# A change to a kernel

A Trainium2 kernel in raw Bass. Each change is traced through the code before it is run; then its result is given, and at the end why.

## The kernel

This version passes the check below. Parts that the changes do not touch are left out, as marked.

~~~python
from contextlib import ExitStack
import numpy as np
import concourse.bass as bass
from concourse import mybir
F32 = mybir.dt.float32
BF16 = mybir.dt.bfloat16
F32R = mybir.dt.float32r
ALU = mybir.AluOpType
ACT = mybir.ActivationFunctionType
AX = mybir.AxisListType
P = 128
B, S, D, H = 32, 64, 128, 16
PAIRS = B // 2
DK0 = D // H
DK1 = 64
HD = H * DK1
J = H // 2
HALF = H * S // 2
QSCALE = 0.5 * float(DK1) ** -0.5
EPS0, EPS1 = 1e-5, 1e-6
BIG = -1e30
SLOT = 16
FIRST = 4
RING = 6
# ... lines 25 to 31 stand in the diff
    return np.stack(halves, axis=1).transpose(0, 1, 4, 2, 3, 5).reshape(B * S, H * S)
def constants():
    p = np.arange(P)
    c = {
# ... lines 36 to 41 stand in the diff
        "power": np.full((P, 1), -0.5),
        "eps0": np.full((P, 1), EPS0),
        "eps1": np.full((P, 1), EPS1),
    }
    return np.concatenate([c[k].astype(np.float32) for k in CONST], axis=1)
def bass_two_blocks(nc, consts, columns, x, xT, ctxn, ctxT, fs, Wq1, Wk1, Wv1, Wq2, Wk2, Wv2, fc1T, fc2T,
                    vecs, fc1b, wq, wk, wv, wo, bq, bk, bv, out):
    with ExitStack() as stack:
        def sb(name, shape, dt=F32):
            return stack.enter_context(nc.sbuf_tensor(name, shape, dt))
        def ps(name, banks=1):
            return stack.enter_context(nc.psum_tensor(name, [P, banks * HALF], F32))
        def sem(name):
            return stack.enter_context(nc.semaphore(name))
        cst = sb("cst", [P, sum(CONST.values())])
        at, cut = {}, 0
        for k, w in CONST.items():
            at[k] = cst[:, cut:cut + w]
            cut += w
        ident = at["ident"]
# ... lines 62 to 68 left out
        wq_sb, wk_sb = sb("wq_sb", [P, HD]), sb("wk_sb", [P, HD])
        wv_sb, wo_sb = sb("wv_sb", [P, HD]), sb("wo_sb", [P, J, D])
        VEC = ("ln1_g", "ln1_b", "ln2_g", "ln2_b", "ln3_g", "ln3_b", "ln_g", "ln_b", "bo", "fc2_b")
        vec_sb = sb("vec_sb", [P, len(VEC), D])
        vec = {n: vec_sb[:, k, :] for k, n in enumerate(VEC)}
        fc1b_sb = sb("fc1b_sb", [P, 1])
        bq_sb, bk_sb, bv_sb = (sb(n, [P, J]) for n in ("bq_sb", "bk_sb", "bv_sb"))
        bq8 = sb("bq8", [P, J])
        obias = sb("obias", [P, D])
        xTs, cTs = sb("xTs", [P, PAIRS * P]), sb("cTs", [P, PAIRS * P])
        xs, cs = sb("xs", [P, PAIRS, D]), sb("cs", [P, PAIRS, D])
        am0, m0s = sb("am0", [P, PAIRS]), sb("m0s", [P, PAIRS])
# ... lines 81 to 88 stand in the diff
            a = Chain()
            a.J, a.EE = ps(name + "_J"), ps(name + "_E", 2)
            a.E, a.X = a.EE[:, 0:HALF], a.EE[:, HALF:2 * HALF]
            a.qk = sb(name + "_qk", [P, 2, P])
            a.kblk = sb(name + "_kblk", [P, H // 2, P])
            a.q0 = sb(name + "_q0", [P, 2, H])
            a.nz = sb(name + "_nz", [P, P], BF16)
            a.off = sb(name + "_off", [P, 2, S], mybir.dt.uint8)
            a.mx = sb(name + "_mx", [P, H])
            a.S = sb(name + "_S", [P, H * S])
            a.V = [sb(name + f"_V{k}", [P, 2, J, 2, SLOT]) for k in range(2)]
            a.PT = sb(name + "_PT", [P, H * S])
            a.zT = sb(name + "_zT", [P, 2, P])
            a.rd = sb(name + "_rd", [P, H])
            a.y, a.zn = a.X[:, 2 * P:3 * P], a.X[:, 3 * P:4 * P]
# ... lines 104 to 120 left out
            a.s_zts = sem(name + "_zts")
# ... lines 122 to 124 left out
        def norm(name, y, g, b, eps):
            l = Chain()
            l.y = y
            l.st = sb(name + "_st", [P, 6])
            l.mv = sb(name + "_mv", [P, 2])
            l.ve = sb(name + "_ve", [P, 1])
            l.rstd = sb(name + "_rstd", [P, 1])
            l.xh = sb(name + "_xh", [P, D])
            l.xg = sb(name + "_xg", [P, D])
            l.g, l.b, l.eps = vec[g], vec[b], eps
            l.s_y, l.s_st, l.s_rstd, l.s_xh, l.s_xg, l.s_out = (
                sem(name + "_" + s) for s in ("y", "st", "rstd", "xh", "xg", "out"))
            return l
        x1 = [sb(f"x1_{k}", [P, D]) for k in range(RING)]
        h2 = [sb(f"h2_{k}", [P, D]) for k in range(RING)]
        x2 = sb("x2", [P, D])
        osb = [sb(f"osb{k}", [P, D]) for k in range(2)]
        A, Bc = attention("A"), attention("B")
# ... lines 143 to 149 stand in the diff
        s_am, s_cm, s_xt, s_xts = (sem(n) for n in ("s_am", "s_cm", "s_xt", "s_xts"))
        s_f1, s_f1s, s_f2, s_f2s, s_f3, s_ffn = (sem(n) for n in ("s_f1", "s_f1s", "s_f2", "s_f2s", "s_f3", "s_ffn"))
        C = Chain()
        C.EE = ps("C_E", 2)
        f = [sb(f"f{k}", [P, H * S]) for k in range(2)]
        cT_hi, cT_lo = ([sb(f"{n}{k}", [P, FIRST * P], F32R) for k in range(2)] for n in ("cT_hi", "cT_lo"))
        wk_hi, wk_lo, wv_hi, wv_lo = (sb(n, [P, HD], F32R) for n in ("wk_hi", "wk_lo", "wv_hi", "wv_lo"))
# ... lines 157 to 179 stand in the diff
            return (Bc.E, Bc.X)[m] if n >= FIRST else own[0].E[m]
        C.s_fl = [sem(f"C_fl{k}") for k in range(2)]
        C.s_k = sem("C_k")
        C.s_chi, C.s_clo, C.s_whi, C.s_wlo = (sem("C_" + n) for n in ("chi", "clo", "whi", "wlo"))
        C.s_ks = sem("C_ks")
        C.s_v = sem("C_v")
        C.s_vs = sem("C_vs")
        C.s_x3t = sem("C_x3t")
        C.s_x3ts = sem("C_x3ts")
        C.s_x3r = sem("C_x3r")
        C.s_q = sem("C_q")
        C.s_qs = sem("C_qs")
        C.s_e = sem("C_e")
        C.s_s = sem("C_s")
        C.s_max = sem("C_max")
        C.s_sub = sem("C_sub")
        C.s_p = sem("C_p")
        C.s_den = sem("C_den")
        C.s_rd = sem("C_rd")
        C.s_nrm = sem("C_nrm")
        C.s_pt = sem("C_pt")
        C.s_pts = sem("C_pts")
        C.s_zt = sem("C_zt")
        C.s_zts = sem("C_zts")
        C.s_o = sem("C_o")
# ... lines 205 to 207 left out
        def run(steps):
            for chain, step, n in PLAN:
                fn = steps.get(chain + "." + step)
# ... lines 211 to 216 left out
        def _(sp):
# ... lines 218 to 235 left out
            sp.dma_start(iota[:], columns.to_broadcast([P, S])).then_inc(w_columns, 16)
            sp.dma_start(wk_sb[:], wk).then_inc(w_keys, 16)
# ... lines 238 to 241 left out
            sp.dma_start(wv_sb[:], wv).then_inc(w_values, 16)
            load_xs(0, 0, FIRST)
            sp.dma_start(vec_sb[:], vecs.rearrange("(o v) d -> o v d", o=1).to_broadcast([P, len(VEC), D])
                         ).then_inc(w_vecs, 16)
            load_cT(1, FIRST, PAIRS)
# ... lines 247 to 251 left out
            sp.dma_start(wo_sb[:], wo.rearrange("(j p) d -> p j d", p=P)).then_inc(w_out, 16)
            sp.dma_start(bv_sb[:], bv).then_inc(w_out, 16)
            sp.dma_start(wq_sb[:], wq).then_inc(w_queries, 16)
            load_xT(1, FIRST, PAIRS)
            load_xs(1, FIRST, PAIRS)
            load_cs(1, FIRST, PAIRS)
            load_f(0)
            load_f(1)
            def next_f(n):
                if n + 2 < PAIRS:
                    load_f(n + 2)
            def store(n):
                sp.wait_ge(L4.s_out, n + 1)
                sp.dma_start(out[n * P:(n + 1) * P, :], osb[n % 2][:]).then_inc(s_st[n % 2], 16)
            run({"C.loadf": next_f, "C.store": store})
            for k in range(2):
                sp.wait_ge(s_st[k], 16 * PAIRS // 2)
        @block.tensor
        def _(pe):
            mm, tr = nc.tensor.matmul, nc.tensor.transpose
            def idle_products(to, count):
                for _ in range(count):
                    last = mm(to, blank[:, 0:P], blank[:], start=True, stop=True)
                return last
            def warm_first(n):
                if n >= WARM:
                    return
                idle_products(Bc.X[:, :], 2).then_inc(warmed, 1)
# ... lines 280 to 295 stand in the diff
                    if a is A:
                        if n in (1, FIRST):
                            pe.wait_ge(s_xT[n // FIRST], 16)
                        if n:
                            pe.wait_ge(A.s_v, n)
                            pe.wait_ge(A.s_cut, 2 * n)
                        xq = xkv = cols(xTs, n)
                    else:
# ... lines 304 to 307 left out
                    mm(a.J[:, 0:P], wqk[0][:], xq, start=True, stop=True)
                    mm(a.J[:, P:2 * P], wqk[1][:], xkv, start=True, stop=True).then_inc(a.s_qkv, 1)
                return step
            def e0(a, wv1):
                def step(n):
                    pe.wait_ge(a.s_q0, n + 1)
                    xkv = cols(xTs, n) if a is A else xc[:, 1]
                    for b in range(2):
                        for r in range(2):
                            mm(a.J[S * r:S * r + S, 2 * P + S * b:2 * P + S * b + S], xkv[:, S * b:S * b + S],
                               wv1[:, S * r:S * r + S], start=True, stop=True)
                    for b in range(2):
                        last = mm(a.J[S * b:S * b + S, 0:H], a.qk[:, 1, S * b:S * b + S], a.q0[:, b], start=True,
                                  stop=True)
                    last.then_inc(a.s_e0, 1)
                return step
            def cnt(a):
                def step(n):
                    pe.wait_ge(a.s_nz, n + 1)
                    if n == 0:
                        pe.wait_ge(ready, 2)
                    for b in range(2):
                        mm(a.J[:, H + H * b:2 * H + H * b], ofb[:, b:b + 1].to_broadcast([P, P]), a.nz[:, 0:P:DK0],
                           start=True, stop=True)
                    mm(a.J[:, 3 * H:3 * H + 2], a.nz[:], ofb[:], start=True, stop=True).then_inc(a.s_cnt, 1)
                return step
            def energy(a, l, causal):
                def step(n):
                    pe.wait_ge(a.s_kblk, n + 1)
                    if a is Bc and n == 0:
                        pe.wait_ge(warmed, WARM)
                    if n:
                        pe.wait_ge(l.s_xh, n)
                    if a is A and n >= 2 * FIRST:
                        pe.wait_ge(C.s_ks, 2 * n + 2)
                    if a is Bc and n >= FIRST:
                        pe.wait_ge(C.s_vs, 2 * n + 2)
                    for hf, bank in enumerate((a.E, a.X)):
                        r = slice(S * hf, S * hf + S)
                        for b in range(2):
                            last = mm(bank[S * b:S * b + S, :], a.qk[r, 0, S * b:S * b + S],
                                      a.kblk[r, :, S * b:S * b + S], start=True, stop=not causal,
                                      skip_group_check=True)
                    if causal:
                        for hf, bank in enumerate((a.E, a.X)):
                            r = slice(S * hf, S * hf + S)
                            for b in range(2):
                                last = mm(bank[S * b:S * b + S, :], eye64[r, :],
                                          later[r, :].unsqueeze(1).to_broadcast([S, 8, S]),
                                          start=False, stop=True, skip_group_check=True)
                    last.then_inc(a.s_e, 1)
                return step
            def pt(a, hf):
                def step(n):
                    pe.wait_ge(a.s_p, 2 * n + 1 + hf)
                    bank = (a.E, a.X)[hf]
                    for j in range(4):
                        last = tr(bank[:, j * P:(j + 1) * P], a.S[:, (4 * hf + j) * P:(4 * hf + j + 1) * P], ident)
                    last.then_inc(a.s_pt, 1)
                return step
            def pv(a, hf):
                def step(n):
# ... lines 370 to 372 left out
                    for j in range(4 * hf, 4 * hf + 4):
                        for b in range(2):
                            q = 32 * (j % 4)
                            c = (j // 4) * P + S * b
                            last = mm(a.E[q:q + 32, c:c + S],
                                      a.V[n % 2][:, b, j].rearrange("p a c -> p (a c)"),
                                      a.PT[:, j * P + S * b:j * P + S * b + S], start=True, stop=True)
                    last.then_inc(a.s_zt, 1)
                return step
            def z(a):
                def step(n):
                    pe.wait_ge(a.s_zts, n + 1)
                    for c in range(2):
                        last = tr(a.X[:, c * P:(c + 1) * P], a.zT[:, c], ident)
                    last.then_inc(a.s_z, 1)
                return step
            def b_tr(n):
                pe.wait_ge(s_cm, n + 1)
                if n:
                    pe.wait_ge(Bc.s_v, n)
                    pe.wait_ge(Bc.s_cut, 2 * n)
                if n > 1:
                    pe.wait_ge(L3.s_xh, n - 1)
                tr(Bc.J[:, 0:P], x1[n % RING][:], ident)
                tr(Bc.J[:, P:2 * P], cm[:], ident).then_inc(s_xt, 1)
            def f1(n):
                pe.wait_ge(L2.s_out, n + 1)
                pe.wait_ge(Bc.s_v, min(n + 2, PAIRS))
                pe.wait_ge(Bc.s_cut, 2 * min(n + 2, PAIRS))
                tr(Bc.J[:, 0:P], x2[:], ident).then_inc(s_f1, 1)
            def f2(n):
# ... lines 404 to 406 left out
                mm(Bc.J[:, P:2 * P], W["fc1T"][:], x2T[:], start=True, stop=True).then_inc(s_f2, 1)
            def f3(n):
                pe.wait_ge(s_f2s, n + 1)
                mm(Bc.J[:, 2 * P:3 * P], hT[:], W["fc2T"][:], start=True, stop=True).then_inc(s_f3, 1)
            def c_k(g):
                def step(n):
# ... lines 413 to 417 left out
                    elif n == FIRST:
                        pe.wait_ge(C.s_vs, 1 + g)
                    elif n < 2 * FIRST:
                        pe.wait_ge(C.s_ks, 2 * n - 1 + g)
                    else:
                        pe.wait_ge(L1.s_xh, n)
                    hi, lo = (w[:, j * P:(j + 1) * P] for w in (wk_hi, wk_lo))
                    chi, clo = cT_hi[group % 2], cT_lo[group % 2]
                    to = key_bank(n, g)
                    mm(to, hi, chi[:], start=True, stop=False)
                    mm(to, lo, chi[:], start=False, stop=False)
                    mm(to, hi, clo[:], start=False, stop=True).then_inc(C.s_k, 1)
                return step
            def c_v(m):
                def step(n):
                    if n == 0:
                        pe.wait_ge(C.s_ks, 2 * FIRST - 1 + m)
                    elif n == 1:
                        pe.wait_ge(C.s_ks, 4 * FIRST - 1 + m)
                    elif n < FIRST:
                        pe.wait_ge(C.s_vs, 2 * n - 1 + m)
                    else:
                        pe.wait_ge(L2.s_xh, n)
                    if n == 0:
                        pe.wait_ge(C.s_wlo, 2)
                    chi, clo = (c[n // FIRST % 2][:, n % FIRST * P:(n % FIRST + 1) * P] for c in (cT_hi, cT_lo))
                    hi, lo = (w[:, m * HALF:(m + 1) * HALF] for w in (wv_hi, wv_lo))
                    to = value_bank(n, m)
                    mm(to, chi, hi, start=True, stop=False)
                    mm(to, chi, lo, start=False, stop=False)
                    mm(to, clo, hi, start=False, stop=True).then_inc(C.s_v, 1)
                return step
            def c_x3t(n):
                pe.wait_ge(L3.s_out, n + 1)
                if n == 0:
                    pe.wait_ge(C.s_vs, 2 * FIRST)
                elif n <= SPLIT:
# ... lines 455 to 462 stand in the diff
                    pe.wait_ge(C.s_x3ts, n + 1)
# ... lines 464 to 470 stand in the diff
                        last = mm(place(n).E[g][:, j * P:(j + 1) * P], wq_sb[:, c:c + P], place(n).x3T[:], start=True, stop=True)
                    last.then_inc(C.s_q, 1)
                return step
            def c_e(n):
                pe.wait_ge(C.s_qs, 2 * n + 2)
                if before(n) >= 0:
                    pe.wait_ge(C.s_zts, 2 * before(n) + 2)
                o = place(n)
                pe.wait_ge(C.s_ks, 2 * FIRST * (n // FIRST) + 2 * FIRST)
                keys = kT[n // FIRST % 2][:, :, n % FIRST * P:(n % FIRST + 1) * P]
                for j in range(J):
                    for hl in range(2):
                        r = slice(DK1 * hl, DK1 * hl + DK1)
                        for b in range(2):
                            last = mm(o.E[b][S * (hl ^ b):S * (hl ^ b) + S, j * S:(j + 1) * S], o.qT[r, j, S * b:S * b + S],
                                      keys[r, j, S * b:S * b + S], start=True, stop=True)
                last.then_inc(C.s_e, 1)
            def c_pt(g):
                def step(n):
                    pe.wait_ge(C.s_nrm, 2 * n + 1 + g)
                    if n < SPLIT:
# ... lines 492 to 494 left out
                    if n == SPLIT:
                        pe.wait_ge(L4.s_y, n)
                    for j in range(4):
                        c = (4 * g + j) * P
                        last = tr(place(n).E[g][:, j * P:(j + 1) * P], place(n).P[:, c:c + P], ident)
                    last.then_inc(C.s_pt, 1)
                return step
            def c_zt(n):
                pe.wait_ge(C.s_pts, 2 * n + 2)
                pe.wait_ge(C.s_vs, 2 * n + 2)
                o = place(n)
                for j in range(J):
                    for hl in range(2):
                        for b in range(2):
                            r, v, c = slice(S * b, S * b + S), (2 * j + hl) * DK1, j * P + S * (hl ^ b)
                            last = mm(o.E[b][DK1 * hl:DK1 * hl + DK1, j * S:(j + 1) * S], V[n % FIRST][r, v:v + DK1],
                                      o.PT[r, c:c + S], start=True, stop=True)
                last.then_inc(C.s_zt, 1)
            def c_o(n):
                pe.wait_ge(C.s_zts, 2 * n + 2)
                if n < SPLIT:
                    pe.wait_ge(C.s_s, 2 * n + 4)
                for j in range(J):
                    last = mm(place(n).E[0][:, 0:D], place(n).zT[:, j].rearrange("p b c -> p (b c)"), wo_sb[:, j],
                              start=(j == 0), stop=(j == J - 1))
                last.then_inc(C.s_o, 1)
            steps = {"K.warm": warm_first, "L.warm": warm_last, "B.tr": b_tr, "B.f1": f1, "B.f2": f2, "B.f3": f3, "C.x3t": c_x3t, "C.e": c_e, "C.zt": c_zt, "C.o": c_o, "C.bvo": bvo,
# ... lines 522 to 528 left out
            pe.wait_ge(blank_ready, 1)
# ... lines 530 to 533 left out
        def _(act):
            def qk(a):
                def step(n):
# ... lines 537 to 539 left out
                    act.copy(a.qk[:].rearrange("p a c -> p (a c)"), a.J[:, 0:2 * P]).then_inc(a.s_qk, 1)
# ... lines 541 to 547 left out
            def pts(a, hf):
                def step(n):
                    act.wait_ge(a.s_pt, 2 * n + 1 + hf)
                    act.copy(a.PT[:, hf * HALF:(hf + 1) * HALF], (a.E, a.X)[hf][:, :]).then_inc(a.s_pts, 1)
                return step
            def zts(a):
                def step(n):
                    act.wait_ge(a.s_zt, 2 * n + 2)
                    act.copy(a.zT[:].rearrange("p a c -> p (a c)"), a.E[:, 0:2 * P]).then_inc(a.s_zts, 1)
# ... lines 557 to 564 left out
            def xts(n):
                act.wait_ge(s_xt, n + 1)
                if n:
                    act.wait_ge(Bc.s_e0, n)
                act.copy(xc[:].rearrange("p a c -> p (a c)"), Bc.J[:, 0:2 * P]).then_inc(s_xts, 1)
            def f1s(n):
                act.wait_ge(s_f1, n + 1)
                act.copy(x2T[:], Bc.J[:, 0:P]).then_inc(s_f1s, 1)
            def f2s(n):
# ... lines 574 to 576 left out
                act.activation(hT[:], Bc.J[:, P:2 * P], ACT.Relu, bias=fc1b_sb[:, 0:1]).then_inc(s_f2s, 1)
            def whi(n):
# ... lines 579 to 581 left out
                act.copy(wk_hi[:], wk_sb[:]).then_inc(C.s_whi, 1)
            def wvhi(n):
# ... lines 584 to 586 left out
                act.copy(wv_hi[:], wv_sb[:]).then_inc(C.s_whi, 1)
# ... lines 588 to 604 left out
            def vs(m):
                def step(n):
# ... lines 607 to 609 left out
                    act.copy(V[n % FIRST][:, m * HALF:(m + 1) * HALF], value_bank(n, m)).then_inc(C.s_vs, 1)
                return step
            def c_zts(r):
                def step(n):
# ... lines 614 to 616 left out
                    act.copy(place(n).zT[:, :, r], place(n).E[r].rearrange("p (j c) -> p j c", c=S)).then_inc(C.s_zts, 1)
                return step
            def x3ts(n):
                act.wait_ge(C.s_x3t, n + 1)
                act.copy(place(n).x3T[:], place(n).E[1][:, 0:P]).then_inc(C.s_x3ts, 1)
            def qs(g):
                def step(n):
                    act.wait_ge(C.s_q, 2 * n + 1 + g)
                    if n == 0:
                        act.wait_ge(bq_ready, 1)
                    for j in range(4):
                        last = act.activation(place(n).qT[:, 4 * g + j], place(n).E[g][:, j * P:(j + 1) * P], ACT.Identity,
                                              bias=bq8[:, 4 * g + j:4 * g + j + 1], scale=QSCALE)
                    last.then_inc(C.s_qs, 1)
# ... lines 631 to 637 left out
            def c_pts(g):
                def step(n):
# ... lines 640 to 642 left out
                    act.copy(place(n).PT[:, g * HALF:(g + 1) * HALF], place(n).E[g]).then_inc(C.s_pts, 1)
                return step
            steps = {"B.cm": b_cm, "B.xts": xts, "B.f1s": f1s, "B.f2s": f2s, "C.x3ts": x3ts, "C.whi": whi, "C.wvhi": wvhi,
                     "C.chi": chi}
            for nm, a in (("A", A), ("B", Bc)):
                steps |= {nm + ".qk": qk(a), nm + ".exp_0": exp(a, 0), nm + ".exp_1": exp(a, 1),
                          nm + ".pts_0": pts(a, 0), nm + ".pts_1": pts(a, 1), nm + ".zts": zts(a)}
            for g in range(2):
                steps |= {f"C.ks_{g}": ks(g), f"C.vs_{g}": vs(g), f"C.zts_{g}": c_zts(g), f"C.qs_{g}": qs(g),
                          f"C.exp_{g}": c_exp(g), f"C.pts_{g}": c_pts(g)}
            run(steps)
        @block.vector
        def _(dve):
            tt, ts = dve.tensor_tensor, dve.tensor_scalar
            dve.memset(blank[:], 0.0).then_inc(blank_ready, 1)
            for a in (A, Bc):
# ... lines 659 to 662 left out
            dve.tensor_copy(ofb[:], at["bsel"]).then_inc(ready, 1)
            ts(later[:], iota[:], at["trow"], BIG, ALU.is_gt, ALU.mult)
            ts(eye64[:], iota[:], at["trow"], None, ALU.is_equal).then_inc(ready, 1)
            def wlo(n):
# ... lines 667 to 669 left out
                tt(wk_lo[:], wk_sb[:], wk_hi[:], ALU.subtract).then_inc(C.s_wlo, 1)
            def wvlo(n):
                if n:
                    return
                dve.wait_ge(C.s_whi, 2)
                tt(wv_lo[:], wv_sb[:], wv_hi[:], ALU.subtract).then_inc(C.s_wlo, 1)
            def c_obias(n):
                if n:
                    return
                dve.wait_ge(w_keys, 16 * 3)
# ... lines 680 to 686 stand in the diff
                if n in (0, FIRST):
                    dve.wait_ge(s_xs[n // FIRST], 16)
                dve.tensor_reduce(am0[:, n:n + FIRST], xs[:, n:n + FIRST], AX.X, ALU.max, apply_absolute_value=True
                                  ).then_inc(s_m0, 1)
                dve.wait_ge(s_m0, 2 * (n // FIRST) + 1)
                ts(m0s[:, n:n + FIRST], am0[:, n:n + FIRST], 0.0, None, ALU.is_gt).then_inc(s_m0, 1)
            def q0(a):
                def step(n):
                    dve.wait_ge(a.s_qk, n + 1)
                    first = a.J[:, 0:P].rearrange("p (b s) -> p b s", b=2)[:, :, 0:1]
                    tt(a.q0[:], at["hmask"].unsqueeze(1).to_broadcast([P, 2, H]), first.to_broadcast([P, 2, H]),
                       ALU.mult).then_inc(a.s_q0, 1)
                return step
            def nz(a):
                def step(n):
                    dve.wait_ge(a.s_e0, n + 1)
                    ts(a.nz[:].rearrange("p (h k) -> p h k", k=DK0),
                       a.J[:, 0:H].unsqueeze(2).to_broadcast([P, H, DK0]), 0.0, None, ALU.not_equal).then_inc(a.s_nz, 1)
                return step
            def cutk(a):
                def step(n):
                    dve.wait_ge(a.s_cnt, n + 1)
                    k = a.qk[:, 1].rearrange("p (b t) -> p b t", b=2)
                    tt(a.off[:], iota[:].unsqueeze(1).to_broadcast([P, 2, S]),
                       a.J[:, 3 * H:3 * H + 2].unsqueeze(2).to_broadcast([P, 2, S]), ALU.is_ge).then_inc(a.s_cut, 1)
                    dve.wait_ge(a.s_cut, 2 * n + 1)
                    k0 = a.J[:, P:2 * P].rearrange("p (b t) -> p b t", b=2)[:, :, 0:1]
                    dve.copy_predicated(k[:, :, 1:S], a.off[:, :, 1:S], k0.to_broadcast([P, 2, S - 1])
                                        ).then_inc(a.s_cut, 1)
                return step
            def v(a):
                def step(n):
# ... lines 719 to 722 left out
                    tt(t[:, :, :, DK0], a.J[:, H:3 * H].rearrange("p (q r) -> p q r", r=2),
                       at["own"].unsqueeze(1).to_broadcast([P, H, 2]), ALU.is_gt).then_inc(a.s_vk, 1)
                    dve.wait_ge(a.s_vk, n + 1)
                    tt(t[:, :, :, 0:DK0],
                       a.J[:, 2 * P:3 * P].rearrange("p (q k) -> p q k", k=DK0).unsqueeze(2).to_broadcast([P, H, 2, DK0]),
                       t[:, :, :, DK0:DK0 + 1].to_broadcast([P, H, 2, DK0]), ALU.mult).then_inc(a.s_v, 1)
                return step
            def maximum(a, hf):
                def step(n):
                    dve.wait_ge(a.s_e, n + 1)
                    m = a.mx[:, 8 * hf:8 * hf + 8]
                    dve.tensor_reduce(m, heads((a.E, a.X)[hf][:, :]), AX.X, ALU.max).then_inc(a.s_max, 1)
                return step
            def sub(a, hf):
                def step(n):
                    m = a.mx[:, 8 * hf:8 * hf + 8]
                    dve.wait_ge(a.s_max, 2 * n + 1 + hf)
                    tt(heads(a.S[:, hf * HALF:(hf + 1) * HALF]), heads((a.E, a.X)[hf][:, :]),
                       m.unsqueeze(2).to_broadcast([P, 8, S]), ALU.subtract).then_inc(a.s_sub, 1)
                return step
            def zn(a):
                def step(n):
                    dve.wait_ge(a.s_z, n + 1)
                    zv = a.X[:, 0:2 * P].rearrange("p (h c) -> p h c", c=SLOT)
                    m = m0s[:, n:n + 1] if a is A else m1[n % 2][:, 0:1]
                    dve.reciprocal(a.rd[:], zv[:, :, DK0]).then_inc(a.s_zn, 1)
                    if a is A:
                        dve.wait_ge(s_m0, 2 * (n // FIRST) + 2)
                    dve.wait_ge(a.s_zn, 2 * n + 1)
                    dve.scalar_tensor_tensor(a.zn.rearrange("p (h k) -> p h k", k=DK0), zv[:, :, 0:DK0], m,
                                             a.rd[:].unsqueeze(2).to_broadcast([P, H, DK0]),
                                             ALU.mult, ALU.mult).then_inc(a.s_zn, 1)
                return step
            def y(a, l):
                def step(n):
                    dve.wait_ge(a.s_zn, 2 * n + 2)
                    tt(l.y, a.zn, xs[:, n] if a is A else x1[n % RING][:], ALU.add).then_inc(l.s_y, 1)
                return step
            def stats(l):
                def step(n):
                    dve.wait_ge(l.s_y, n + 1)
                    dve.bn_stats(l.st[:], l.y).then_inc(l.s_st, 1)
                    dve.wait_ge(l.s_st, 2 * n + 1)
                    if n:
                        dve.wait_ge(l.s_rstd, 2 * n)
                    dve.bn_aggr(l.mv[:], l.st[:]).then_inc(l.s_st, 1)
                return step
            def xh(l):
                def step(n):
# ... lines 772 to 782 stand in the diff
                dve.tensor_reduce(am1[:], x1[n % RING][:], AX.X, ALU.max, apply_absolute_value=True).then_inc(s_am, 1)
                dve.wait_ge(s_am, 2 * n + 1)
                ts(m1[n % 2][:], am1[:], 0.0, None, ALU.is_gt).then_inc(s_am, 1)
            def b_y3(n):
                dve.wait_ge(s_f3, n + 1)
                if n == 0:
                    dve.wait_ge(w_vecs, 16)
                tt(ffn, Bc.J[:, 2 * P:3 * P], vec["fc2_b"], ALU.add).then_inc(s_ffn, 1)
                dve.wait_ge(s_ffn, n + 1)
                dve.scalar_tensor_tensor(L3.y, ffn, m0s[:, n:n + 1], x2[:], ALU.mult, ALU.add
                                         ).then_inc(L3.s_y, 1)
            def fadd(g):
                def step(n):
# ... lines 796 to 801 left out
                    e = place(n).EE[:].rearrange("p (b j t) -> p j b t", b=2, t=S)[:, 4 * g:4 * g + 4]
                    tt(sc.rearrange("p (j b t) -> p j b t", b=2, t=S),
                       f[n % 2][:, g * HALF:(g + 1) * HALF].rearrange("p (j b t) -> p j b t", b=2, t=S), e, ALU.add
                       ).then_inc(C.s_s, 1)
                return step
            def c_max(g):
                def step(n):
                    sc = place(n).S[:, g * HALF:(g + 1) * HALF]
                    dve.wait_ge(C.s_s, 2 * n + 1 + g)
                    dve.tensor_reduce(place(n).mx[:, 8 * g:8 * g + 8], heads(sc), AX.X, ALU.max).then_inc(C.s_max, 1)
                return step
            def den(g):
                def step(n):
                    dve.wait_ge(C.s_p, 2 * n + 1 + g)
                    d = place(n).den[:, 8 * g:8 * g + 8]
                    dve.tensor_reduce(d, heads(place(n).P[:, g * HALF:(g + 1) * HALF]), AX.X, ALU.add).then_inc(C.s_den, 1)
# ... lines 818 to 820 left out
            def c_y(n):
                dve.wait_ge(C.s_o, n + 1)
                dve.wait_ge(C.s_x3r, n + 1)
                if n:
                    dve.wait_ge(L4.s_xh, n)
                tt(L4.y, place(n).E[0][:, 0:D], x3r[:], ALU.add).then_inc(L4.s_y, 1)
            steps = {"A.m0": m0, "B.am": b_am, "B.y3": b_y3, "C.y": c_y, "C.obias": c_obias, "C.wlo": wlo, "C.wvlo": wvlo,
# ... lines 828 to 838 left out
        def _(pool):
            tt, ts = pool.tensor_tensor, pool.tensor_scalar
            def kblk(a):
                def step(n):
                    pool.wait_ge(a.s_cut, 2 * n + 2)
                    tt(a.kblk[:], a.qk[:, 1].unsqueeze(1).to_broadcast([P, 8, P]),
                       at["rmask"].unsqueeze(2).to_broadcast([P, 8, P]), ALU.mult).then_inc(a.s_kblk, 1)
                return step
            def rstd(l):
                def step(n):
                    pool.wait_ge(l.s_st, 2 * n + 2)
                    tt(l.ve[:], l.mv[:, 1:2], at[l.eps], ALU.add).then_inc(l.s_rstd, 1)
                    pool.wait_ge(l.s_rstd, 2 * n + 1)
                    tt(l.rstd[:], l.ve[:], at["power"], ALU.pow).then_inc(l.s_rstd, 1)
                return step
            def gb(l, out_of, *free, stored=False):
                def step(n):
                    if n == 0:
                        pool.wait_ge(w_vecs, 16)
                    pool.wait_ge(l.s_xh, n + 1)
                    if n:
                        pool.wait_ge(l.s_out, n)
                    tt(l.xg[:], l.xh[:], l.g, ALU.mult).then_inc(l.s_xg, 1)
# ... lines 862 to 865 left out
                    if stored and n > 1:
                        pool.wait_ge(s_st[n % 2], 16 * (n // 2))
                    tt(out_of(n), l.xg[:], l.b, ALU.add).then_inc(l.s_out, 1)
                return step
            def x3c(n):
                pool.wait_ge(L3.s_out, n + 1)
                if n:
                    pool.wait_ge(L4.s_y, n)
# ... lines 874 to 879 stand in the diff
                pool.wait_ge(C.s_chi, n // FIRST + 1)
                k = n // FIRST % 2
                tt(cT_lo[k][:], cTs[:, n * P:(n + FIRST) * P], cT_hi[k][:], ALU.subtract).then_inc(C.s_clo, 1)
            def c_sub(g):
                def step(n):
                    pool.wait_ge(C.s_max, 2 * n + 1 + g)
                    v = heads(place(n).S[:, g * HALF:(g + 1) * HALF])
                    tt(v, v, place(n).mx[:, 8 * g:8 * g + 8].unsqueeze(2).to_broadcast([P, 8, S]),
                       ALU.subtract).then_inc(C.s_sub, 1)
                return step
            def nrm(g):
                def step(n):
                    pool.wait_ge(C.s_rd, 2 * n + 1 + g)
                    pr = heads(place(n).P[:, g * HALF:(g + 1) * HALF])
# ... lines 894 to 900 stand in the diff
                     "B.3gb": gb(L3, lambda n: h2[n % RING][:], (C.s_x3r, 1, RING), (C.s_x3t, 1, RING)),
                     "C.gb": gb(L4, lambda n: osb[n % 2][:], stored=True)}
            for k, l in (("A.", L1), ("B.", L2), ("B.3", L3), ("C.", L4)):
                steps[k + "rstd"] = rstd(l)
            pool.wait_ge(w_self, 16 * 5)
            run(steps)
PLAN = """
K.warm#0 A.qkv#0 K.warm#1 A.qk#0 A.q0#0 A.e0#0 A.nz#0 A.cnt#0 C.whi#0 K.warm#2 A.cut#0 A.v#0 C.chi#0 K.warm#3
A.kblk#0 K.warm#4 C.wlo#0 A.qkv#1 C.clo#0 C.wvhi#0 A.e#0 C.k_0#0 A.qk#1 A.max_0#0 A.max_1#0 C.k_1#0 C.ks_0#0
A.q0#1 A.sub_0#0 A.e0#1 C.ks_1#0 A.sub_1#0 C.k_0#1 A.exp_0#0 A.nz#1 A.exp_1#0 A.cnt#1 A.pt_0#0 A.cut#1
A.pt_1#0 A.pts_0#0 A.v#1 C.k_1#1 A.kblk#1 A.pts_1#0 A.m0#0 C.ks_0#1 A.pv_0#0 A.pv_1#0 C.wvlo#0 A.qkv#2 A.zts#0
C.ks_1#1 A.z#0 C.k_0#2 C.chi#4 A.zn#0 C.k_1#2 A.y#0 C.ks_0#2 A.st#0 C.ks_1#2 C.k_0#3 A.rstd#0 C.k_1#3 C.ks_0#3
A.xh#0 A.gb#0 A.e#1 C.ks_1#3 C.clo#4 B.am#0 C.v_0#0 A.max_0#1 B.cm#0 A.qk#2 A.max_1#1 C.v_1#0 C.vs_0#0 A.q0#2
A.sub_0#1 B.tr#0 A.e0#2 B.xts#0 A.sub_1#1 A.exp_0#1 B.qkv#0 A.nz#2 A.exp_1#1 A.cnt#2 A.pt_0#1 A.v#2 B.qk#0
A.pt_1#1 A.pts_0#1 B.q0#0 C.k_0#4 A.cut#2 A.pts_1#1 A.kblk#2 C.vs_1#0 A.pv_0#1 A.pv_1#1 B.e0#0 A.zts#1
C.ks_0#4 A.z#1 C.k_1#4 A.zn#1 C.k_0#5 A.y#1 C.ks_1#4 A.st#1 A.qkv#3 C.ks_0#5 B.nz#0 C.k_1#5 A.rstd#1 C.k_0#6
A.xh#1 C.ks_1#5 A.gb#1 B.cnt#0 A.e#2 B.cut#0 B.v#0 B.kblk#0 B.am#1 K.warm#5 A.qk#3 C.k_1#6 A.max_0#2 B.cm#1
C.ks_0#6 A.q0#3 B.tr#1 A.sub_0#2 A.e0#3 B.xts#1 A.max_1#2 C.ks_1#6 B.e#0 A.nz#3 A.exp_0#2 A.sub_1#2 A.cnt#3
B.qkv#1 B.max_0#0 A.exp_1#2 A.pt_0#2 B.max_1#0 B.qk#1 A.pt_1#2 A.pts_0#2 B.sub_0#0 C.k_0#7 A.pts_1#2 B.sub_1#0
B.exp_0#0 A.pv_0#2 A.pv_1#2 B.q0#1 A.v#3 B.e0#1 A.zts#2 A.cut#3 B.exp_1#0 A.z#2 B.pt_0#0 A.kblk#3 A.zn#2
B.pt_1#0 B.pts_0#0 B.nz#1 C.k_1#7 A.y#2 B.pts_1#0 A.st#2 B.cnt#1 C.ks_0#7 B.pv_0#0 B.cut#1 B.pv_1#0 A.rstd#2
C.v_0#1 B.v#1 B.zts#0 C.ks_1#7 B.kblk#1 A.xh#2 B.z#0 C.vs_0#1 A.e#3 B.zn#0 B.y#0 B.st#0 A.qkv#4 A.max_0#3
B.rstd#0 C.v_1#1 A.max_1#3 C.v_0#2 C.vs_1#1 B.xh#0 A.sub_0#3 A.qk#4 B.gb#0 B.e#1 C.vs_0#2 A.q0#4 A.sub_1#3
A.exp_0#3 A.gb#2 B.f1#0 C.v_1#2 B.max_0#1 B.f1s#0 A.exp_1#3 B.max_1#1 B.f2#0 A.pt_0#3 B.f2s#0 B.sub_0#1
# ... lines 925 to 931 stand in the diff
A.pt_1#4 A.pts_0#4 B.sub_0#2 C.e#0 B.cm#3 B.3xh#1 B.exp_0#2 B.sub_1#2 B.3gb#1 A.pts_1#4 B.tr#3 C.fadd_0#0
A.pv_0#4 B.exp_1#2 A.pv_1#4 C.fadd_1#0 B.xts#3 B.pt_0#2 A.zts#4 C.max_0#0 B.pt_1#2 C.loadf#0 B.pts_0#2 A.z#4
A.nz#5 C.x3t#1 C.sub_0#0 B.pts_1#2 C.max_1#0 B.qkv#3 A.cnt#5 A.zn#4 B.pv_0#2 B.qk#3 B.pv_1#2 C.sub_1#0 B.q0#3
A.cut#5 B.e0#3 B.zts#2 C.x3ts#1 A.y#4 C.exp_0#0 A.kblk#5 A.v#5 C.q_0#1 C.exp_1#0 B.nz#3 A.st#4 B.z#2 C.den_0#0
C.qs_0#1 B.cnt#3 A.qkv#6 C.q_1#1 A.rstd#4 C.den_1#0 C.nrm_0#0 A.xh#4 C.qs_1#1 B.zn#2 A.e#5 C.nrm_1#0 B.y#2
B.st#2 C.pt_0#0 B.cut#3 A.qk#6 B.rstd#2 C.pt_1#0 A.q0#6 A.max_0#5 C.pts_0#0 B.kblk#3 A.e0#6 C.pts_1#0
A.max_1#5 C.zt#0 B.v#3 B.xh#2 A.sub_0#5 B.gb#2 B.e#3 C.zts_0#0 A.nz#6 A.exp_0#5 A.sub_1#5 A.gb#4 A.cnt#6
C.zts_1#0 B.f1#2 B.max_0#3 A.pt_0#5 B.f1s#2 B.max_1#3 B.f2#2 A.pts_0#5 C.e#1 B.f2s#2 B.sub_0#3 A.exp_1#5
B.sub_1#3 B.exp_0#3 B.f3#2 A.cut#6 A.pt_1#5 B.exp_1#3 B.y3#2 B.pt_0#3 A.kblk#6 A.pts_1#5 B.pt_1#3 C.fadd_0#1
B.pts_0#3 A.pv_0#5 B.pts_1#3 B.3st#2 A.pv_1#5 B.pv_0#3 C.fadd_1#1 A.zts#5 B.pv_1#3 B.3rstd#2 A.z#5 B.am#4
C.o#0 C.max_0#1 B.cm#4 B.zts#3 B.3xh#2 A.v#6 B.3gb#2 A.zn#5 B.tr#4 A.qkv#7 C.sub_0#1 C.max_1#1 B.xts#4 B.z#3
C.x3t#2 A.y#5 B.qkv#4 C.y#0 C.x3ts#2 C.sub_1#1 A.st#5 C.exp_0#1 C.q_0#2 B.zn#3 B.qk#4 A.rstd#5 B.q0#4
C.exp_1#1 C.den_0#1 C.q_1#2 C.qs_0#2 B.y#3 C.nrm_0#1 A.xh#5 B.e0#4 B.st#3 C.qs_1#2 A.e#6 B.nz#4 C.den_1#1
B.rstd#3 B.xh#3 B.cnt#4 C.nrm_1#1 C.pt_0#1 A.qk#7 B.cut#4 C.v_0#4 C.pts_0#1 C.st#0 B.kblk#4 C.chi#8 C.pt_1#1
A.max_0#6 C.v_1#4 B.v#4 C.pts_1#1 C.vs_0#4 A.q0#7 A.sub_0#6 C.zt#1 C.vs_1#4 C.rstd#0 A.max_1#6 A.exp_0#6 B.e#4
B.gb#3 C.xh#0 C.zts_0#1 A.sub_1#6 C.zts_1#1 A.pt_0#6 B.max_0#4 C.clo#8 A.exp_1#6 B.f1#3 C.e#2 B.max_1#4
A.pts_0#6 B.sub_0#4 B.f1s#3 A.gb#5 B.f2#3 C.fadd_0#2 A.e0#7 B.f2s#3 C.x3c#1 C.fadd_1#2 B.exp_0#4 C.gb#0 B.f3#3
# ... lines 949 to 951 left out
B.xts#5 B.z#4 C.x3c#2 C.x3t#3 A.zn#6 B.qkv#5 A.kblk#7 C.x3ts#3 B.zn#4 C.q_0#3 B.qk#5 C.exp_1#2 A.y#6 B.q0#5
A.st#6 B.e0#5 C.qs_0#3 B.y#4 A.v#7 A.rstd#6 C.q_1#3 B.st#4 C.nrm_0#2 A.xh#6 A.qkv#8 B.nz#5 C.qs_1#3 C.den_1#2
B.cnt#5 B.rstd#4 A.e#7 B.cut#5 C.nrm_1#2 B.xh#4 C.pt_0#2 A.qk#8 B.v#5 C.v_0#5 B.gb#4 C.pts_0#2 A.q0#8
A.max_0#7 C.pt_1#2 C.vs_0#5 A.max_1#7 A.gb#6 B.f1#4 C.v_1#5 B.f1s#4 A.sub_0#7 C.pts_1#2 B.kblk#5 B.f2#4 A.m0#8
A.exp_0#7 C.zt#2 C.vs_1#5 A.sub_1#7 B.f2s#4 A.pt_0#7 C.st#1 C.zts_0#2 B.f3#4 B.am#6 C.zts_1#2 C.rstd#1 B.e#5
B.y3#4 A.pts_0#7 B.cm#6 B.3st#4 C.e#3 A.exp_1#7 B.max_0#5 B.3rstd#4 C.xh#1 A.pt_1#7 C.fadd_0#3 A.e0#8
A.pts_1#7 C.fadd_1#3 A.pv_0#7 B.3xh#4 A.pv_1#7 C.max_0#3 B.3gb#4 B.tr#6 A.zts#7 C.o#2 B.max_1#5 B.xts#6
C.sub_0#3 B.sub_0#5 B.sub_1#5 B.exp_0#5 C.x3t#4 A.z#7 C.max_1#3 C.exp_0#3 B.qkv#6 C.x3ts#4 C.y#2 B.pt_0#5
B.exp_1#5 C.sub_1#3 C.den_0#3 C.q_0#4 B.qk#6 B.pts_0#5 A.zn#7 C.nrm_0#3 C.q_1#4 C.exp_1#3 A.y#7 A.nz#8
C.qs_0#4 A.st#7 B.pt_1#5 B.q0#6 C.den_1#3 A.rstd#7 A.cnt#8 B.e0#6 B.pts_1#5 B.pv_0#5 C.qs_1#4 A.xh#7 C.nrm_1#3
B.pv_1#5 A.cut#8 C.k_0#8 A.v#8 B.zts#5 A.gb#7 C.pt_0#3 B.nz#6 C.ks_0#8 C.st#2 B.z#5 C.pt_1#3 A.kblk#8
C.pts_0#3 B.zn#5 C.k_1#8 C.pts_1#3 B.y#5 B.cnt#6 B.st#5 C.zt#3 C.ks_1#8 B.cut#6 B.rstd#5 B.am#7 A.e#8
C.zts_0#3 B.xh#5 C.zts_1#3 B.v#6 B.gb#5 C.e#4 A.max_0#8 C.gb#1 A.sub_0#8 B.f1#5 C.v_0#6 A.max_1#8 B.f1s#5
B.kblk#6 C.store#1 A.exp_0#8 C.fadd_0#4 B.f2#5 C.loadf#3 C.v_1#6 C.vs_0#6 A.sub_1#8 B.f2s#5 A.pt_0#8 C.max_0#4
A.exp_1#8 B.f3#5 C.rstd#2 A.qkv#9 B.y3#5 C.vs_1#6 A.pt_1#8 C.sub_0#4 B.cm#7 B.3st#5 B.e#6 A.qk#9 A.pts_0#8
A.q0#9 C.fadd_1#4 B.3rstd#5 A.pts_1#8 A.e0#9 C.exp_0#4 B.3xh#5 A.pv_0#8 A.nz#9 A.pv_1#8 B.3gb#5 B.max_0#6
# ... lines 968 to 1100 left out
~~~

## The check

Each version is built for the chip and then run in the instruction-level simulator with its race detector on. The run must end, and the outputs must be finite and agree with the reference within bounds. A version can fail by a data race, a semaphore race, a deadlock, NaN or inf, wrong values, a read of memory that it has not written, or a refusal by the build. The simulator fills memory that was never written with NaN and refuses most reads of bytes that still belong to an earlier tile.

## Change 1, to the kernel above

~~~diff
--- before.py
+++ after.py
@@ -25,7 +25,7 @@
 SPLIT = 12
 WARM = 6
 COOL = 6
-CONST = dict(ident=P, hmask=H, rmask=H // 2, bsel=2, trow=1, own=2, power=1, eps0=1, eps1=1)
+CONST = dict(ident=P, hmask=H, rmask=H // 2, bsel=2, trow=1, own=2, power=1, eps0=1, eps1=1, ones=1)
 def by_half(fs):
     f = fs.reshape(PAIRS, 2, J, 2, S, S)
     halves = [np.stack([f[:, b, :, c ^ b] for b in range(2)], axis=2) for c in range(2)]
@@ -36,6 +36,7 @@
         "ident": np.eye(P),
         "hmask": p[:, None] // DK0 == np.arange(H)[None],
         "rmask": (p[:, None] % S) // DK0 == np.arange(H // 2)[None],
+        "ones": np.ones((P, 1)),
         "bsel": p[:, None] // S == np.arange(2)[None],
         "trow": p[:, None] % S,
         "own": np.where(p[:, None] // S == np.arange(2)[None], p[:, None] % S, 2 * S),
@@ -81,8 +82,8 @@
         w_self, w_columns, w_vecs, w_block0, w_ffn, w_keys, w_values, w_queries, w_out = (
             sem(n) for n in ("w_self", "w_columns", "w_vecs", "w_block0", "w_ffn", "w_keys", "w_values", "w_queries", "w_out"))
         s_xT, s_xs, s_cs, s_cT = ([sem(f"{n}_{k}") for k in range(2)] for n in ("s_xT", "s_xs", "s_cs", "s_cT"))
-        s_m0, ready, bvo_ready, bq_ready, blank_ready, warmed = (
-            sem(n) for n in ("s_m0", "ready", "bvo_ready", "bq_ready", "blank_ready", "warmed"))
+        s_m0, ready, bvw_ready, bvo_ready, bq_ready, blank_ready, warmed = (
+            sem(n) for n in ("s_m0", "ready", "bvw_ready", "bvo_ready", "bq_ready", "blank_ready", "warmed"))
         class Chain:
             pass
         def attention(name):
@@ -143,7 +144,7 @@
         L1 = norm("L1", A.y, "ln1_g", "ln1_b", "eps0")
         L2 = norm("L2", Bc.y, "ln2_g", "ln2_b", "eps0")
         L3 = norm("L3", Bc.J[:, 0:P], "ln3_g", "ln3_b", "eps0")
-        L4 = norm("L4", sb("L4_y", [P, D])[:], "ln_g", "ln_b", "eps1")
+        L4 = norm("L4", A.J[:, 3 * P:4 * P], "ln_g", "ln_b", "eps1")
         cm, xc = sb("cm", [P, D]), sb("xc", [P, 2, P])
         am1, m1 = sb("am1", [P, 1]), [sb(f"m1_{k}", [P, 1]) for k in range(2)]
         x2T, hT, ffn = sb("x2T", [P, P]), sb("hT", [P, P]), Bc.J[:, 3 * P:4 * P]
@@ -157,23 +158,25 @@
         kT = [sb(f"kT{k}", [P, J, FIRST * P]) for k in range(2)]
         V = [sb(f"C_V{k}", [P, HD]) for k in range(FIRST)]
         x3r = sb("x3r", [P, D])
-        own = [Chain(), Chain()]
+        own = [Chain(), Chain(), Chain()]
         for k, o in enumerate(own):
-            o.EE = (C.EE, A.EE)[k]
+            o.EE = (C.EE, A.EE, Bc.EE)[k]
             o.E = [o.EE[:, b * HALF:(b + 1) * HALF] for b in range(2)]
-            o.S = A.S if k else sb("Sc", [P, H * S])
-            o.P = A.S if k else sb("Pc", [P, H * S])
-            o.PT = A.PT if k else sb("PTc", [P, H * S])
-            o.qT = A.kblk if k else sb("qT", [P, J, P])
-            o.zT = (wk_sb if k else sb("C_zT", [P, HD]))[:].rearrange("p (j b c) -> p j b c", b=2, c=S)
+            o.S = (A.S, Bc.S)[k - 1] if k else sb("Sc", [P, H * S])
+            o.P = (A.S, Bc.S)[k - 1] if k else sb("Pc", [P, H * S])
+            o.PT = (A.PT, Bc.PT)[k - 1] if k else sb("PTc", [P, H * S])
+            o.qT = (A.kblk, Bc.kblk)[k - 1] if k else sb("qT", [P, J, P])
+            o.zT = ((wk_sb, wv_sb)[k - 1] if k else sb("C_zT", [P, HD]))[:].rearrange("p (j b c) -> p j b c", b=2, c=S)
             o.x3T = sb(f"x3T{k}", [P, P])
             o.mx, o.den, o.rd = (sb(f"C_{nm}{k}", [P, H]) for nm in ("mx", "den", "rd"))
         def place(n):
+            if n == PAIRS - 1:
+                return own[2]
             return own[n % 2 if n >= SPLIT else 0]
         def before(n):
             if n <= SPLIT:
                 return n - 1
-            return n - 2 if n > SPLIT + 1 else -1
+            return n - 2 if SPLIT + 1 < n < PAIRS - 1 else -1
         def key_bank(n, g):
             return (A.E, A.X)[g] if n >= 2 * FIRST else own[0].E[g]
         def value_bank(n, m):
@@ -280,16 +283,15 @@
             def warm_last(n):
                 if n >= COOL:
                     return
-                pe.wait_ge(L2.s_xh, PAIRS)
-                idle_products(Bc.X[:, :], 3)
+                pe.wait_ge(L3.s_xh, PAIRS)
+                idle_products(Bc.J[:, :], 3)
             def bvo(n):
                 if n:
                     return
-                pe.wait_ge(w_out, 16 * 2)
-                pe.wait_ge(C.s_vs, 2 * FIRST)
-                for j in range(J):
-                    last = mm(own[0].E[0][:, 0:D], bv_sb[:, j:j + 1].to_broadcast([P, P]), wo_sb[:, j],
-                              start=(j == 0), stop=(j == J - 1))
+                pe.wait_ge(bvw_ready, 3)
+                for j in range(2):
+                    last = mm(A.J[:, 3 * P:4 * P], at["ones"].to_broadcast([P, P]), own[0].P[:, j * D:(j + 1) * D],
+                              start=(j == 0), stop=(j == 1))
                 last.then_inc(bvo_ready, 1)
             def qkv(a, wqk):
                 def step(n):
@@ -455,8 +457,10 @@
                     pe.wait_ge(C.s_s, 2 * n)
                 elif n == SPLIT + 1:
                     pe.wait_ge(L1.s_xh, PAIRS)
+                elif n < PAIRS - 1:
+                    pe.wait_ge(C.s_zts, 2 * n - 2)
                 else:
-                    pe.wait_ge(C.s_zts, 2 * n - 2)
+                    pe.wait_ge(L2.s_xh, PAIRS)
                 tr(place(n).E[1][:, 0:P], h2[n % RING][:], ident).then_inc(C.s_x3t, 1)
             def c_q(g):
                 def step(n):
@@ -464,7 +468,7 @@
                     if n == 0:
                         pe.wait_ge(w_queries, 16)
                         pe.wait_ge(bvo_ready, 2)
-                    elif g == 0 and n > 1 and n != SPLIT + 1:
+                    elif g == 0 and n > 1 and n not in (SPLIT + 1, PAIRS - 1):
                         pe.wait_ge(L4.s_y, n - 1)
                     for j in range(4):
                         c = (4 * g + j) * P
@@ -680,7 +684,7 @@
                 dve.wait_ge(w_vecs, 16)
                 ts(bq8[:], bq_sb[:], QSCALE, None, ALU.mult).then_inc(bq_ready, 1)
                 dve.wait_ge(bvo_ready, 1)
-                tt(obias[:], own[0].E[0][:, 0:D], vec["bo"], ALU.add).then_inc(bvo_ready, 1)
+                tt(obias[:], A.J[:, 3 * P:4 * P], vec["bo"], ALU.add).then_inc(bvo_ready, 1)
             def m0(n):
                 if n % FIRST:
                     return
@@ -772,11 +776,7 @@
                     dve.wait_ge(l.s_rstd, 2 * n + 2)
                     if n:
                         dve.wait_ge(l.s_xg, n)
-                    if l is L4:
-                        dve.scalar_tensor_tensor(l.xh[:], l.y, l.mv[:, 0:1], l.rstd[:].to_broadcast([P, D]),
-                                                 ALU.subtract, ALU.mult).then_inc(l.s_xh, 1)
-                    else:
-                        ts(l.xh[:], l.y, l.mv[:, 0:1], l.rstd[:, 0:1], ALU.subtract, ALU.mult).then_inc(l.s_xh, 1)
+                    ts(l.xh[:], l.y, l.mv[:, 0:1], l.rstd[:, 0:1], ALU.subtract, ALU.mult).then_inc(l.s_xh, 1)
                 return step
             def b_am(n):
                 dve.wait_ge(L1.s_out, n + 1)
@@ -874,6 +874,15 @@
                 else:
                     pool.wait_ge(bvo_ready, 2)
                 tt(x3r[:], h2[n % RING][:], obias[:], ALU.add).then_inc(C.s_x3r, 1)
+            def bvw(n):
+                pool.wait_ge(w_out, 16 * 2)
+                w = own[0].P
+                tt(w[:].rearrange("p (j d) -> p j d", d=D), wo_sb[:], bv_sb[:].unsqueeze(2).to_broadcast([P, J, D]),
+                   ALU.mult).then_inc(bvw_ready, 1)
+                pool.wait_ge(bvw_ready, 1)
+                tt(w[:, 0:4 * D], w[:, 0:4 * D], w[:, 4 * D:8 * D], ALU.add).then_inc(bvw_ready, 1)
+                pool.wait_ge(bvw_ready, 2)
+                tt(w[:, 0:2 * D], w[:, 0:2 * D], w[:, 2 * D:4 * D], ALU.add).then_inc(bvw_ready, 1)
             def clo(n):
                 if n % FIRST:
                     return
@@ -894,7 +903,7 @@
                     tt(pr, pr, place(n).rd[:, 8 * g:8 * g + 8].unsqueeze(2).to_broadcast([P, 8, S]),
                        ALU.mult).then_inc(C.s_nrm, 1)
                 return step
-            steps = {"C.x3c": x3c, "C.clo": clo, "C.sub_0": c_sub(0), "C.sub_1": c_sub(1), "C.nrm_0": nrm(0), "C.nrm_1": nrm(1),
+            steps = {"C.bvw": bvw, "C.x3c": x3c, "C.clo": clo, "C.sub_0": c_sub(0), "C.sub_1": c_sub(1), "C.nrm_0": nrm(0), "C.nrm_1": nrm(1),
                      "A.kblk": kblk(A), "B.kblk": kblk(Bc),
                      "A.gb": gb(L1, lambda n: x1[n % RING][:], (L2.s_y, 1, RING)),
                      "B.gb": gb(L2, lambda n: x2[:], (L3.s_y, 1, 1)),
@@ -925,7 +934,7 @@
 A.pt_1#3 C.vs_1#2 B.sub_1#1 B.f3#0 B.exp_0#1 C.v_0#3 B.y3#0 B.exp_1#1 B.pt_0#1 A.pts_0#3 B.3st#0 B.pt_1#1
 A.pts_1#3 B.am#2 B.3rstd#0 A.e0#4 B.pts_0#1 A.pv_0#3 B.pts_1#1 A.nz#4 A.pv_1#3 B.3xh#0 B.pv_0#1 B.cm#2 A.m0#4
 B.pv_1#1 B.3gb#0 A.zts#3 A.cnt#4 B.tr#2 B.zts#1 A.z#3 A.cut#4 C.v_1#3 B.xts#2 C.vs_0#3 A.zn#3 A.kblk#4 B.z#1
-C.vs_1#3 B.qkv#2 A.y#3 B.zn#1 C.bvo#0 B.qk#2 A.st#3 B.q0#2 B.y#1 A.rstd#3 B.st#1 A.v#4 B.rstd#1 B.e0#2 A.xh#3
+C.vs_1#3 B.qkv#2 A.y#3 B.zn#1 C.bvw#0 C.bvo#0 B.qk#2 A.st#3 B.q0#2 B.y#1 A.rstd#3 B.st#1 A.v#4 B.rstd#1 B.e0#2 A.xh#3
 C.obias#0 A.gb#3 A.qkv#5 B.nz#2 B.xh#1 B.cnt#2 C.x3t#0 B.cut#2 A.e#4 B.gb#1 C.x3ts#0 B.v#2 B.kblk#2 B.am#3
 B.f1#1 A.qk#5 C.q_0#0 A.max_0#4 B.f1s#1 A.max_1#4 B.f2#1 C.q_1#0 A.sub_0#4 B.f2s#1 C.x3c#0 C.qs_0#0 A.sub_1#4
 B.f3#1 B.e#2 B.y3#1 A.exp_0#4 A.q0#5 B.3st#1 A.exp_1#4 A.e0#5 B.max_0#2 C.qs_1#0 B.3rstd#1 A.pt_0#4 B.max_1#2
~~~

### Trace

1. The hunks in order.
- CONST and `constants()`: new one-column `ones`, last in `CONST`.
- Semaphores: new `bvw_ready`.
- `L4.y`: from SBUF `L4_y` to PSUM `A.J[:, 3P:4P]`.
- `own`: third member on `Bc.EE`, `Bc.S`, `Bc.PT`, `Bc.kblk`, `wv_sb`. `place(15)` is `own[2]`, and `before(15)` is -1.
- `warm_last`: target `Bc.J`, wait `L3.s_xh`.
- `bvo`: target `A.J[:, 3P:4P]`, operands `ones` and `own[0].P`, wait `bvw_ready` 3 in place of `w_out` 32 and `C.s_vs` 8.
- `c_x3t`: for n=15, wait `L2.s_xh` 16. `c_q`: no `L4.s_y` wait at 15.
- `c_obias`: reads `A.J[:, 3P:4P]`. `xh`: one `ts` form for all norms.
- New GpSimd step `bvw`, entered in `steps` and in PLAN as `C.bvw#0`.

2. Constant column. `concatenate` follows `CONST` order and `at` cuts by the same widths, so `ones` is the last column. The width of `cst` comes from `sum(CONST.values())`. The DRAM `consts` comes from the same function, and the growth is 4 bytes per partition. Closed.

3. `bvw` arithmetic. `w` is [P, 1024], viewed as 8 blocks of 128. The first product is wo[p,j,d]*bv[p,j]. The second adds blocks 4-7 to blocks 0-3, and the third adds blocks 2-3 to blocks 0-1. The ones matmul then sums partitions over blocks 0 and 1, giving the old sum over j and p. The in-place adds read each element where they write it. All operands are in SBUF, which GpSimd may access. The waits at 1 and 2 order its dependent instructions. Closed.

4. Who else uses `own[0].P` (`Pc`)? C's first exponentials come behind `c_q(0)` at n=0, which has `pe.wait_ge(bvo_ready, 2)`. Count 2 follows obias, which follows bvo, which follows the third `bvw` increment. PE's later reads of `wo_sb` inherit the `w_out` wait through `bvw_ready` 3. Closed.

5. Removed `C.s_vs` 8 wait. bvo no longer writes `own[0].E[0]`, and `c_x3t(0)` still has `pe.wait_ge(C.s_vs, 2 * FIRST)` before C reuses those banks. Closed.

6. Pair 15 on B's storage. `x3t#15` writes `Bc.X[:, 0:P]` after `L2.s_xh` 16. Could `vs#15` still be reading `Bc.E` or `Bc.X`? `B.e#15` has `pe.wait_ge(C.s_vs, 2 * n + 2)`, which is 32, and the sixteenth L2 xh lies behind it. B's last transposes of `Bc.S`, last reads of `Bc.PT` and energy reads of `Bc.kblk` all precede that xh. `wv_sb` is read only by `wvhi` and `wvlo` among the printed lines, both placed at n=0. `before(14)` stays 12, and `before(15)` needs no wait on a fresh place. Waits inside fadd, exp and pt are partly left out, so nothing is asserted about them.

7. `warm_last`. It writes all of `Bc.J` after `L3.s_xh` 16, the last read of `L3.y`. Could PE block itself here? That depends on whether every `L.warm` step comes after `B.f3#15` in the plan, and those plan lines are left out.

8. `xh` for L4. `ts` reads `l.y` in PSUM with two [P,1] fp32 scalars, `mv` and `rstd`, the form L1 to L3 use. `c_y` reads one PSUM tensor (`E[0]`) and one SBUF tensor (`x3r`), then writes fp32 to PSUM. This respects the one-PSUM-input rule for VectorE. Closed for legality.

9. Bytes of `A.J[:, 384:512]`. A's chain uses columns 0:256 (qkv), 256:384 (e0) and 0:50 (e0, cnt). No bytes are shared. bvo's write is read by obias after `bvo_ready` 1. `C.y#0` waits `C.s_x3r` 1, which GpSimd's `x3c` raises at n=0 behind its wait for `bvo_ready` 2 from obias, and each later `c_y` waits `L4.s_xh` n. There is no byte race here.

10. The bank is another matter. `A.J` is [P, 512] fp32, exactly one 2 KiB bank. The Trainium skill's PSUM page says a TensorE write and a VectorE access to one bank and quadrant at the same time are a collision even at disjoint columns. What orders PE and VectorE across this bank now?

11. First trip, bvo. PE order has `A.cnt#4`, then `B.qkv#2`, then `C.bvo#0`. VectorE has `A.cut#4`, zn#3, y#3 and others, then `A.v#4`, which reads `a.J[:, H:3 * H]` and `a.J[:, 2 * P:3 * P]`. bvo waits only `pe.wait_ge(bvw_ready, 3)`. GpSimd's `bvw` needs `w_out` and its own queue, where `A.kblk#4` requires `A.s_cut` 10. That places bvo after cut#4, but nothing there requires `A.s_v` 5. No printed wait of `A.v#4` names bvo either. Two matmuls into all 128 partitions of `A.J` can therefore meet `A.v#4` reading the same bank.

12. Next, obias. It reads `A.J` on VectorE after `A.v#4`. PE's `A.qkv#5` waits `pe.wait_ge(A.s_v, n)` with n=5 and `A.s_cut` 10. Both are met before obias starts. Nothing makes qkv#5 wait `bvo_ready` 2, so qkv#5 writes columns 0:256 while obias reads 384:512.

13. Middle trip, `C.y#0`. The plan puts `A.qkv#7` on PE before `C.x3t#2`, and `C.y#0` on VectorE after `A.y#5`. qkv#7 needs `A.s_v` 7, already given by `A.v#6`. `C.y#0` needs `C.s_o` 1 and `C.s_x3r` 1. Neither waits for the other. `A.qk#7` on ScalarE then reads `A.J` with only qkv ordering printed around it, while L4's bn_stats and xh also read the bank. The pattern recurs while A and C overlap. At n=15 A's own work is finished, so the last trips are harmless.

14. Does the printed code otherwise keep banks apart? `c_o` at n<SPLIT writes `E[0][:, 0:D]` and waits `C.s_s` 2n+4. By bytes, 2n+3 would do, since `fadd_0` alone covers j 0 to 3. `c_x3t` likewise waits both fadds although it writes only columns 0:128. In `Bc.J`, `f1#n` waits `Bc.s_v` n+2 and `b_tr` waits `L3.s_xh`, so L3's phase excludes B's phase. These waits fit a discipline by bank. The new `A.J` uses carry no such wait.

15. Weighing. The earliest fault is bvo against `A.v#4`, then obias against `A.qkv#5`, then repeated `c_y`, stats and xh accesses against A's qkv, qk, e0 and cnt. The missing orders are definite in the printed code, while actual simultaneity depends on timing. Byte-level ordering, arithmetic and the pair 15 move hold as far as printed. The forecast is a PSUM bank conflict on `A.J`. The remaining doubt is whether the detector counts disjoint columns of one bank.

Verdict before the run: it fails with a data race (chance of passing: 37 in 100).

### Result

The version failed with a data race.

~~~text
PsumBankConflict: PSUM bank conflict (core 0): PE WRITE(A_J) and the earlier DVE READ(A_J) both use PSUM bank 0, partitions 0-31, and nothing orders them: the earlier instruction is DVE instruction #126 and engine PE is only synchronized with DVE instructions through #113.
Prior Instruction I-5535 : DVE TensorTensor wait:S[A_vk]>=5 out=[dt.float32@A_V0_set:[[512, 128], [16, 32], [1, 8]]] in=[dt.float32@A_J_set+256:[[512, 128], [8, 16], [0, 2], [1, 8]], dt.float32@A_V0_set+8:[[512, 128], [16, 32], [0, 8]]] op=AluOpType.mult  update:S[A_v]++1
Current Instruction I-643 :  PE Matmult wait:S[bvw_ready]>=3 out=[dt.float32@A_J_set+384:[[512, 128], [1, 128]]] in=[dt.float32@Pc_set:[[1024, 128], [1, 128]], dt.float32@cst_set+160:[[161, 128], [0, 128]]] start_tensor_calc=True stop_tensor_calc=False tile_size=(128, 128) tile_position=(0, 0) 
~~~

## Why change 1 failed

Another version passed the same check. Against the failing version (the hunks that bear on the fault; 4 others are left out):

~~~diff
--- before.py
+++ after.py
@@ -144,7 +144,7 @@
         L1 = norm("L1", A.y, "ln1_g", "ln1_b", "eps0")
         L2 = norm("L2", Bc.y, "ln2_g", "ln2_b", "eps0")
         L3 = norm("L3", Bc.J[:, 0:P], "ln3_g", "ln3_b", "eps0")
-        L4 = norm("L4", A.J[:, 3 * P:4 * P], "ln_g", "ln_b", "eps1")
+        L4 = norm("L4", sb("L4_y", [P, D])[:], "ln_g", "ln_b", "eps1")
         cm, xc = sb("cm", [P, D]), sb("xc", [P, 2, P])
         am1, m1 = sb("am1", [P, 1]), [sb(f"m1_{k}", [P, 1]) for k in range(2)]
         x2T, hT, ffn = sb("x2T", [P, P]), sb("hT", [P, P]), Bc.J[:, 3 * P:4 * P]
@@ -283,14 +281,15 @@
             def warm_last(n):
                 if n >= COOL:
                     return
-                pe.wait_ge(L3.s_xh, PAIRS)
-                idle_products(Bc.J[:, :], 3)
+                pe.wait_ge(L2.s_xh, PAIRS)
+                idle_products(Bc.X[:, :], 3)
             def bvo(n):
                 if n:
                     return
                 pe.wait_ge(bvw_ready, 3)
+                pe.wait_ge(C.s_vs, 2 * FIRST)
                 for j in range(2):
-                    last = mm(A.J[:, 3 * P:4 * P], at["ones"].to_broadcast([P, P]), own[0].P[:, j * D:(j + 1) * D],
+                    last = mm(own[0].E[0][:, 0:D], at["ones"].to_broadcast([P, P]), own[0].P[:, j * D:(j + 1) * D],
                               start=(j == 0), stop=(j == 1))
                 last.then_inc(bvo_ready, 1)
             def qkv(a, wqk):
@@ -684,7 +681,7 @@
                 dve.wait_ge(w_vecs, 16)
                 ts(bq8[:], bq_sb[:], QSCALE, None, ALU.mult).then_inc(bq_ready, 1)
                 dve.wait_ge(bvo_ready, 1)
-                tt(obias[:], A.J[:, 3 * P:4 * P], vec["bo"], ALU.add).then_inc(bvo_ready, 1)
+                tt(obias[:], own[0].E[0][:, 0:D], vec["bo"], ALU.add).then_inc(bvo_ready, 1)
             def m0(n):
                 if n % FIRST:
                     return
~~~

`bvo` now issues two matmuls into `A.J[:, 3 * P:4 * P]` after only `pe.wait_ge(bvw_ready, 3)`. VectorE's fifth `v(A)` step, the one waiting `A_vk` >= 5, reads `a.J[:, 2 * P:3 * P]`. `A.J` is 512 fp32 wide, one 2 KiB bank. The columns differ (256 to 383 against 384 to 511), but bank and partitions are the same. In the plan `C.bvo#0` stands before `A.v#4`. The `bvw_ready` chain goes back through GpSimd's `A.kblk#4`, which needs only `A.s_cut` 10. Nothing makes PE wait for `A.s_v` 5, so PE is synchronized through DVE #113 while the read is #126.

The repair sends `bvo` and `obias` back to `own[0].E[0]`, restores `pe.wait_ge(C.s_vs, 2 * FIRST)` for ScalarE's reads of that bank, and returns `L4.y` to SBUF. That is a cure: these accesses leave A's bank. `c_q` still waits `bvo_ready` 2.

The deciding rule, order by bank and quadrant, is in both the message and the Trainium skill's PSUM page. That page measured TensorE-write against VectorE-read at disjoint columns as an error with wrong read data, so a chip is harmed whenever the two overlap in time.

The trace in hindsight. Step 11 decided it: it named the reported pair, PE's `bvo` against the `A.v#4` read, and the missing `A.s_v` 5. The result settles the doubt in step 15: the checker does count disjoint columns of one bank.

The further faults in steps 12 and 13 (`obias` against `A.qkv#5`, `c_y` against `A.qkv#7`) are likely and not run, since the run stopped at the first; the passing version has neither, as `obias` and `L4.y` no longer touch `A.J`.

Steps 6 and 7, and the ScalarE remark and last-trip claim of step 13, rest partly on left-out lines. The move of pair 15 to B's storage seems to be undone in the passing version as well (those hunks are left out, but the shown line numbers and the restored `warm_last` fit that), so its safety stays open.

To carry over. When a scratch result moves into unused columns of a PSUM bank that another chain still uses, list every engine's access to that whole bank and find a wait ordering each one, because disjoint columns do not separate TensorE from VectorE.
